# A change to a kernel

A Trainium2 kernel in raw Bass. Each change is traced through the code before it is run; then its result is given, and at the end why.

## The inputs

From the reference program:

~~~python
kernel_name = 'mk_gnn_ffn_d2_gnn_r16_ad7b88'
~~~

The reference program's inputs, by name, type and shape:

~~~text
x: float32 [6250, 256]
src: int32 [100000]
dst: int32 [100000]
edge_weight: float32 [100000]
L0_gnn_W: float32 [256, 256]
L0_gnn_bias: float32 [256]
L0_gnn_gamma: float32 [256]
L0_gnn_beta: float32 [256]
L0_ffn_attention_mask: float32 [8, 1, 1, 256]
L0_ffn_wr: float32 [256, 1]
L0_ffn_br: float32 [1]
L0_ffn_w1: float32 [256, 1024]
L0_ffn_b1: float32 [1024]
L0_ffn_w2: float32 [1024, 256]
L0_ffn_b2: float32 [256]
L1_gnn_W1: float32 [256, 256]
L1_gnn_b1: float32 [256]
L1_gnn_W2: float32 [256, 256]
L1_gnn_b2: float32 [256]
L1_gnn_eps: float32 [1]
L1_gnn_offset: float32 [256]
L1_gnn_scale: float32 [256]
L1_ffn_Wr: float32 [256, 8]
L1_ffn_br: float32 [8]
L1_ffn_ln_g: float32 [8, 256]
L1_ffn_ln_b: float32 [8, 256]
L1_ffn_W1: float32 [8, 256, 1024]
L1_ffn_b1: float32 [8, 1024]
L1_ffn_W2: float32 [8, 1024, 256]
L1_ffn_b2: float32 [8, 256]
~~~

## The kernel

This version passes the check below. Parts that the changes do not touch are left out, as marked.

~~~python
from contextlib import ExitStack, contextmanager
import concourse.bass as bass
from concourse import mybir
ALU = mybir.AluOpType
ACT = mybir.ActivationFunctionType
AX = mybir.AxisListType
F32 = mybir.dt.float32
I32 = mybir.dt.int32
U32 = mybir.dt.uint32
F32R = mybir.dt.float32r
P = 128
D = 256
KD = D // P
N = 6250
NT = -(-N // P)
NLAST = N - (NT - 1) * P
E = 100000
EJ = -(-E // P)
ETAIL = E - (P - 1) * EJ
NB = NT + 1
SORT_J = 23
SORT_STEPS = EJ // SORT_J
PER = 3
CHUNKS = -(-((E + NT * (P - 1)) // P + 1) // 32) * 32
REC = 4
GB = 16
GSEM = 4
STEPS = CHUNKS // GB
BANK = 512
GROUP = 7
GROUPS = NT // GROUP
TOPK = max(1, int(0.5 * N)) - 1
NE = 8
HM = 1024
MT = 2 * P
# ... lines 36 to 43 left out
    def __init__(self, engine, sem):
        self.engine, self.sem, self.base, self.n = engine, sem, 0, 0
# ... lines 46 to 57 left out
def wait(engine, sem, value):
    if not (isinstance(value, int) and value <= 0):
        engine.wait_ge(sem, value)
def build(nc, x, src, dst, edge_weight, g0_w, g0_bias, g0_gamma, g0_beta, f0_wr, f0_br, f0_w1, f0_b1, f0_w2, f0_b2,
          g1_w1, g1_b1, g1_w2, g1_b2, g1_eps, g1_offset, g1_scale, m_wr, m_br, m_g, m_b, m_w1, m_b1, m_w2, m_b2, out):
    dram = lambda name, shape, dt=F32: nc.dram_tensor(name, shape, dt, kind="Internal").ap()
    table = [dram("table0", (NT * P, D)), dram("table1", (NT * P, D))]
# ... lines 65 to 71 left out
    with ctx:
        def sem(name):
            return ctx.enter_context(nc.semaphore(name))
        def sb(name, shape, dt=F32, at=None):
            return (at or ctx).enter_context(nc.sbuf_tensor(name, shape, dt))
        s = Steps(nc.vector, sem("vector_step"))
        dma_open = sem("indirect_dma_open")
        psum = ctx.enter_context(nc.psum_tensor("psum", [P, 8, BANK], F32))
        X = sb("X", [P, NT + 1, D])
        ident = sb("ident", [P, P])
        columns = sb("columns", [P, P])
        before = sb("before", [P, P])
        ones = sb("ones", [P, P])
# ... lines 85 to 87 left out
        stats = sb("stats", [P, NT, 6])
# ... lines 89 to 102 left out
        def row(of, t):
            return of[:, bass.ds(t, 1), :].rearrange("p a d -> p (a d)")
        def group_rows(of, g):
            return of[:, bass.ts(g, GROUP), :]
        def each_group(body):
            for g in range(GROUPS):
                body(g, g, g > 0)
        def over_groups(engine, body):
            body(0, 0, False)
            body(1, 1, False)
            with engine.Fori(1, GROUPS // 2) as i:
                body(2 * i, 0, True)
                body(2 * i + 1, 1, True)
            body(GROUPS - 1, 0, True)
        def row_stats(dve, steps, rows):
            with steps.loop(0, GROUPS, 1) as g:
                for m in range(GROUP):
                    ins = dve.bn_stats(row(stats, g * GROUP + m), row(rows, g * GROUP + m))
                steps(ins)
            row_moments(dve, steps)
        def row_moments(dve, steps):
            mean, var = moments[:, :, 0], moments[:, :, 1]
            steps(dve.tensor_tensor(mean, stats[:, :, 1], stats[:, :, 4], ALU.add))
            steps(dve.tensor_scalar(mean, mean, 0.5, None, ALU.mult))
            steps(dve.tensor_tensor(rstd[:], stats[:, :, 1], stats[:, :, 4], ALU.subtract))
            steps(dve.scalar_tensor_tensor(rstd[:], rstd[:], 0.25, rstd[:], ALU.mult, ALU.mult))
            steps(dve.tensor_tensor(var, stats[:, :, 2], stats[:, :, 5], ALU.add))
            steps(dve.scalar_tensor_tensor(var, var, 1.0 / D, rstd[:], ALU.mult, ALU.add))
# ... lines 131 to 141 left out
        with ExitStack() as scope, nc.Block() as block:
# ... lines 143 to 150 left out
            count = here("count", [P, NB])
# ... lines 152 to 175 left out
            xt = here("xt", [P, PER, KD, P])
# ... lines 177 to 184 left out
            counted = sem("counted")
# ... lines 186 to 195 left out
            turned, turned_out = sem("h_turned"), sem("h_turned_out")
            made, made_out = sem("h_made"), sem("h_made_out")
            stored = [sem(f"h_stored{u}") for u in range(PER)]
            @block.sync
            def _(sp):
# ... lines 201 to 230 left out
            def _(pool):
# ... lines 232 to 248 left out
            def _(dve):
# ... lines 250 to 320 left out
            def _(act):
                def fill(k, u, reused):
                    if reused is not None:
                        act.wait_ge(scattered[u], reused)
                    at = bass.ts(k, SORT_J)
# ... lines 326 to 353 left out
            def _(pe):
                pe.wait_ge(consts_done, 1)
                pe.wait_ge(counted, NB)
                pe.matmul(psum[:, 0, 0:NB], before[:], count[:], start=True, stop=True).then_inc(totals, 1)
                pe.matmul(psum[:, 1, 0:NB], ones[:], count[:], start=True, stop=True).then_inc(totals, 1)
                pe.wait_ge(w0_loaded, 16)
                def tile(t, u, earlier):
# ... lines 361 to 365 left out
                    ins.then_inc(turned, 1)
                    pe.wait_ge(turned_out, t + 1)
                    if earlier is not None:
                        pe.wait_ge(made_out, earlier)
                    for k in range(KD):
                        ins = pe.matmul(psum[:, 2 + PER + u, 0:D], xt[:, u, k, :], w0[:, k, :], start=k == 0, stop=k == KD - 1)
                    ins.then_inc(made, 1)
                for t in range(PER):
                    tile(t, t, None)
                with pe.Fori(1, NT // PER) as i:
                    for u in range(PER):
                        tile(PER * i + u, u, PER * i + (u + 1 - PER))
# ... lines 378 to 397 stand in the diff
            def load(self, sp):
                sp.dma_start(self.w1[:], g1_w1.rearrange("(k p) n -> p k n", p=P)).then_inc(self.loaded, 16)
                sp.dma_start(self.w2[:], g1_w2.rearrange("(k p) n -> p k n", p=P)).then_inc(self.loaded, 16)
                sp.dma_start(self.b1[:], g1_b1).then_inc(self.loaded, 16)
# ... lines 402 to 428 stand in the diff
            def steps_of(self, dve, k, done):
# ... lines 430 to 447 stand in the diff
                done(dve.reciprocal(self.root[:], self.root[:]))
                done(dve.scalar_tensor_tensor(row(X, t), self.centred[:], self.root[:, 0:1], row(X, t), ALU.mult, ALU.add))
            def add_offset(self, dve):
                dve.wait_ge(self.loaded, self.LOADS * 16)
                for g in range(GROUPS):
                    ins = dve.tensor_tensor(group_rows(X, g), group_rows(X, g), self.offset[:].unsqueeze(1).to_broadcast([P, GROUP, D]),
                                            ALU.add)
                s(ins)
        def order_finishes(dve):
            chunk_tile_n = chunk_tile[0:1, 0:CHUNKS].rearrange("a (n g) -> a n g", g=GB)[:, :, 0]
            s(dve.tensor_copy(complete[:], chunk_tile_n))
            s(dve.memset(complete[:, 0:1], 0.0))
            s(dve.memset(finished[:, 0:1], 0.0))
            s(dve.tensor_tensor_scan(finished[:, 1:], ones[0:1, 0:STEPS], complete[:], 0.0, ALU.add, ALU.min))
# ... lines 462 to 473 stand in the diff
                got = here("got", [P, 2, GB, D])
# ... lines 475 to 495 stand in the diff
                    sp.dma_start(rec[:, GB:CHUNKS, :], by_chunk[:, GB:CHUNKS, :]).then_inc(rec_in, 16)
                    if through_mlp:
                        tiles_of.load(sp)
                @block.gpsimd
                def _(pool):
                    for n in range(STEPS):
                        u = n % 2
                        if n < 2:
# ... lines 504 to 510 stand in the diff
                                    got[:, u, j, :], None, rows,
                                    bass.IndirectOffsetOnAxis(ap=rec[:, n * GB + j, 0:1].bitcast(U32), axis=0)
                                ).then_inc(gathered[u][g], 16)
                @block.vector
                def _(dve):
                    def make_routes(n, g):
# ... lines 517 to 522 left out
                        ins.then_inc(routed, 1)
                    def add_sums(n, g):
                        first = n * GB + g * GSEM
                        _, tiles = nc.values_load_multi_w_load_instructions(
                            chunk_tile[0:1, first:first + GSEM], engines=(mybir.EngineType.DVE,), min_val=0, max_val=NT - 1,
                            skip_runtime_bounds_check_because="the map is clamped to the tiles")
                        if n + 1 < STEPS:
# ... lines 530 to 624 stand in the diff
                self.ready, self.turned, self.out = sem(name + "ring_ready"), sem(name + "turned"), sem(name + "turned_out")
            def normalise(self, dve, g, u):
                for m in range(GROUP):
                    ins = normalise_tile(dve, self.ring[:, u, m, :], X, g * GROUP + m)
                ins.then_inc(self.ready, 1)
            def turn(self, pe, g, u, m, again):
                if m == 0:
                    pe.wait_ge(self.ready, g + 1)
                if again:
                    pe.wait_ge(self.out, g * GROUP + (m + 1 - GROUP))
                for k in range(KD):
                    ins = pe.transpose(psum[:, m, k * P:(k + 1) * P], self.ring[:, u, m, k * P:(k + 1) * P], ident[:])
                ins.then_inc(self.turned, 1)
        class TokenWeights:
            def __init__(self, scope):
                here = lambda what, shape, dt=F32: sb("f0_" + what, shape, dt, scope)
                self.ht = here("ht", [P, HB * MT])
                self.w1_hi, self.w1_lo = here("w1_hi", [P, KD * HB * P], F32R), here("w1_lo", [P, KD * HB * P], F32R)
                self.w2, self.w2_hi = here("w2", [P, HB * D]), here("w2_hi", [P, HB * D], F32R)
                self.w2_lo = here("w2_lo", [P, HB * D], F32R)
                self.b1, self.b2, self.b2_hi = here("b1", [P, HB]), here("b2", [1, D]), here("b2_hi", [1, D], F32R)
                self.b2_lo, self.ones_r = here("b2_lo", [1, D], F32R), here("ones_r", [1, P], F32R)
                self.loaded, self.high, self.low = sem("f0_weights"), sem("f0_weights_hi"), sem("f0_weights_lo")
            def load(self, sp):
                sp.dma_start(self.ht[:].rearrange("p (k n) -> p k n", k=KD), f0_w1.rearrange("(k p) n -> p k n", p=P)).then_inc(self.loaded, 16)
                sp.dma_start(self.w2[:].rearrange("p (k n) -> p k n", k=HB), f0_w2.rearrange("(k p) n -> p k n", p=P)).then_inc(self.loaded, 16)
                sp.dma_start(self.b1[:], f0_b1).then_inc(self.loaded, 16)
                sp.dma_start(self.b2[:], f0_b2.rearrange("(a n) -> a n", a=1)).then_inc(self.loaded, 16)
            def split_high(self, act):
                act.wait_ge(self.loaded, 64)
                act.copy(self.w1_hi[:], self.ht[:]).then_inc(self.high, 1)
                act.copy(self.w2_hi[:], self.w2[:]).then_inc(self.high, 1)
                act.copy(self.b2_hi[:], self.b2[:]).then_inc(self.high, 1)
                act.copy(self.ones_r[:], ones[0:1, :]).then_inc(self.high, 1)
            def split_low(self, pool):
                pool.wait_ge(self.high, 4)
                pool.tensor_tensor(self.w1_lo[:], self.ht[:], self.w1_hi[:], ALU.subtract).then_inc(self.low, 1)
                pool.tensor_tensor(self.w2_lo[:], self.w2[:], self.w2_hi[:], ALU.subtract).then_inc(self.low, 1)
                pool.tensor_tensor(self.b2_lo[:], self.b2[:], self.b2_hi[:], ALU.subtract).then_inc(self.low, 1)
        HB = HM // P
        assert f0_w1.shape[1] == HM
        token_scope = ctx.enter_context(ExitStack())
        token = TokenWeights(token_scope)
        with ExitStack() as scope, nc.Block() as block:
            here = lambda what, shape, dt=F32: sb("bn_" + what, shape, dt, scope)
# ... lines 670 to 682 stand in the diff
                for to, of in ((gamma, g0_gamma), (beta, g0_beta), (bias, g0_bias)):
                    sp.dma_start(to[:], of).then_inc(params, 16)
                sp.dma_start(wr[:], f0_wr.partition_broadcast(P)).then_inc(params, 16)
                sp.dma_start(f0_br_row[:], f0_br.partition_broadcast(P)).then_inc(params, 16)
                token.load(sp)
                sp.wait_ge(params, 80)
            @block.scalar
# ... lines 690 to 704 stand in the diff
                        act.wait_ge(turn.turned, g * GROUP + (m + 1))
                        act.copy(AT[:, :, bass.ds((g * GROUP + m) * P, P)], psum[:, m, 0:D].rearrange("p (k n) -> p k n", k=KD)
                                 ).then_inc(turn.out, 1)
                over_groups(act, turn_out)
            @block.gpsimd
            def _(pool):
                token.split_low(pool)
                def residual(g, u, again):
                    pool.wait_ge(turn.ready, g + 1)
                    pool.tensor_tensor(group_rows(X, g), group_rows(X, g), turn.ring[:, u, :, :], ALU.add).then_inc(ring_used, 1)
# ... lines 715 to 730 stand in the diff
            def _(dve):
                for k in range(KD):
                    ins = dve.bn_aggr(node_moments[:, k, :], node_stats[:, k, 0:NT, :].rearrange("p i s -> p (i s)"))
                s(ins)
                dve.wait_ge(params, 80)
                dve.tensor_scalar(root[:], node_moments[:, :, 1], 1e-5, None, ALU.add).then_inc(var_ready, 1)
                s(dve.tensor_tensor(shift[:], node_moments[:, :, 0], bias[:], ALU.add))
                s(dve.tensor_tensor(shift[:], bias[:], shift[:], ALU.subtract))
                dve.wait_ge(root_ready, 2)
# ... lines 740 to 754 stand in the diff
                        dve.wait_ge(turn.turned, g * GROUP - GROUP)
                        dve.wait_ge(ring_used, g - 1)
                    turn.normalise(dve, g, u)
                    dve.wait_ge(turn.ready, g + 1)
                    dve.tensor_tensor(scored[:], turn.ring[:, u, :, :], wr[:].unsqueeze(1).to_broadcast([P, GROUP, D]),
                                      ALU.mult).then_inc(score_step, 1)
                    dve.wait_ge(score_step, 2 * g + 1)
                    dve.tensor_reduce(wgt[:, bass.ts(g, GROUP)], scored[:], AX.X, ALU.add).then_inc(score_step, 1)
# ... lines 763 to 765 left out
        class TopK:
            STEPS = 36
            def __init__(self, scope):
# ... lines 769 to 776 left out
                self.counted, self.counted_all, self.done = sem("topk_counted"), sem("topk_all"), sem("topk_done")
            def product(self, pe, n):
                if not isinstance(n, int) or n < 34:
                    pe.wait_ge(self.counted, n + 1)
# ... lines 781 to 785 left out
            def search(self, dve, s):
# ... lines 787 to 789 left out
                counted, counted_all = self.counted, self.counted_all
# ... lines 791 to 837 left out
        with ExitStack() as scope, nc.Block() as block:
            here = lambda what, shape, dt=F32: sb("f0_" + what, shape, dt, scope)
            ht, w1_hi, w1_lo, w2_hi, w2_lo = token.ht, token.w1_hi, token.w1_lo, token.w2_hi, token.w2_lo
            b1, b2_hi, b2_lo, ones_r = token.b1, token.b2_hi, token.b2_lo, token.ones_r
# ... lines 842 to 845 left out
            hid, hid_out, h_hi, h_split = sem("f0_hid"), sem("f0_hid_out"), sem("f0_h_hi"), sem("f0_h_split")
            made, made_out = sem("f0_made"), sem("f0_made_out")
            QUARTER = HB * MT // 4
# ... lines 849 to 851 left out
            def rounds(engine, start, work):
                def at(n, u):
# ... lines 854 to 871 left out
            def _(pe):
# ... lines 873 to 899 left out
            def _(act):
                def work(n, searching, part):
# ... lines 902 to 905 left out
                    if part(1):
                        m, u = part(1)
                        wait(act, made, 2 * (m - 1))
                        for q in range(4):
                            wait(act, h_split, 4 * (m - 1) + (q + 1))
                            for b in range(q * HB // 4, (q + 1) * HB // 4):
                                act.wait_ge(hid, m * HB + (b + 1))
                                act.activation(ht[:, b * MT:(b + 1) * MT], psum[:, 1 + b % 4, 0:MT], ACT.Gelu_apprx_tanh,
                                               bias=b1[:, b:b + 1]).then_inc(hid_out, 1)
                            of = slice(q * QUARTER, (q + 1) * QUARTER)
# ... lines 916 to 926 left out
            def _(pool):
                def work(n, searching, part):
# ... lines 929 to 933 left out
                    if part(1):
                        m, u = part(1)
                        for q in range(4):
                            of = slice(q * QUARTER, (q + 1) * QUARTER)
# ... lines 938 to 941 left out
            def _(dve):
                topk.search(dve, s)
                with s.loop(0, GROUPS, 2) as g:
                    for m in range(GROUP):
                        t = g * GROUP + m
                        own = row(X, t).rearrange("p (k n) -> p k n", k=KD)
                        dve.wait_ge(made_out, t + 1)
# ... lines 949 to 955 left out
        with ExitStack() as scope, nc.Block() as block:
            eps1 = sb("eps1", [P, 1], at=scope)
            eps_in, eps_ready = sem("t1_eps_in"), sem("t1_eps_ready")
            stored = sem("t1_stored")
            turn = Turn("t1_", scope, GROUPS)
            table_rows = table[1].rearrange("(t p) d -> p t d", p=P)
            @block.sync
            def _(sp):
                sp.dma_start(eps1[:], g1_eps.partition_broadcast(P)).then_inc(eps_in, 16)
                def store(g, u, again):
                    sp.wait_ge(turn.ready, g + 1)
                    sp.dma_start(table_rows[:, bass.ts(g, GROUP), :], turn.ring[:, u, :, :]).then_inc(stored, 16)
                each_group(store)
                sp.wait_ge(stored, 16 * GROUPS)
                sp.wait_ge(eps_in, 16)
            @block.scalar
# ... lines 972 to 994 stand in the diff
            C = 2 * NT
            wr, br = here("wr", [P, KD, NE]), here("br", [P, NE])
            xr = here("xr", [P, GROUP, D])
            root2 = here("root2", [P, NT])
            logit, work, work2 = here("logit", [P, NT, NE]), here("work", [P, NT, NE]), here("work2", [P, NT, NE])
# ... lines 1000 to 1009 left out
            at = here("at", [P, C, NE])
# ... lines 1011 to 1017 left out
            turn = Turn("r_", scope, GROUPS)
# ... lines 1019 to 1026 left out
            def _(sp):
# ... lines 1028 to 1043 left out
            def _(act):
# ... lines 1045 to 1047 left out
                def turn_out(g, u, again):
                    for m in range(GROUP):
                        act.wait_ge(turn.turned, g * GROUP + (m + 1))
                        if again or u:
                            act.wait_ge(scored, g * GROUP + (m + 1 - GROUP))
                        act.copy(xr[:, m, :], psum[:, m, 0:D]).then_inc(turn.out, 1)
# ... lines 1054 to 1060 left out
            def _(pe):
# ... lines 1062 to 1089 left out
            def _(dve):
# ... lines 1091 to 1174 left out
        with ExitStack() as scope, nc.Block() as block:
            here = lambda what, shape, dt=F32: sb("e_" + what, shape, dt, scope)
            w1, w2 = here("w1", [P, KD * HM]), here("w2", [P, HB * D])
            w1_hi, w1_lo = here("w1_hi", [P, 2, KD * HM], F32R), here("w1_lo", [P, 2, KD * HM], F32R)
            w2_hi, w2_lo = here("w2_hi", [P, 2, HB * D], F32R), here("w2_lo", [P, 2, HB * D], F32R)
            gain, shift = here("gain", [P, NE, KD]), here("shift", [P, NE, KD])
            b1, b2 = here("b1", [P, NE, HB]), here("b2", [P, NE, D])
            nodes = here("nodes", [P, 2, 2], I32)
            rows = here("rows", [P, 2, 2, D])
            xt = here("xt", [P, KD * MT])
# ... lines 1185 to 1193 left out
            turned, x_ready = sem("e_turned"), sem("e_x_ready")
            hid, hid_out, h_split = sem("e_hid"), sem("e_hid_out"), sem("e_h_split")
            made, made_out = sem("e_made"), sem("e_made_out")
            stored = [sem("e_stored0"), sem("e_stored1")]
            QUARTER = HB * MT // 4
            def rounds(engine, start, work, loop=None):
                def at(n, u, left):
# ... lines 1201 to 1219 left out
            def _(sp):
# ... lines 1221 to 1237 left out
            def _(pool):
# ... lines 1239 to 1256 left out
            def _(pe):
# ... lines 1258 to 1363 left out
        RING = 2 * GROUP
# ... lines 1365 to 1370 left out
            def _(pool):
                for c in range(2 * NT):
                    if c >= RING:
                        pool.wait_ge(added, c - RING + 1)
                    pool.indirect_dma_start(got[:, c % RING, :], None, slots_out,
                                            bass.IndirectOffsetOnAxis(ap=slot[:, c:c + 1].bitcast(U32), axis=0)
                                            ).then_inc(fetched[c % RING // 2], 16)
            @block.vector
            def _(dve):
                with dve.Fori(0, NT // GROUP) as g:
                    for r in range(RING):
                        own = X[:, bass.ds(g * GROUP + r // 2, 1), :].rearrange("p a d -> p (a d)")
                        if r % 2 == 0:
                            dve.wait_ge(fetched[r // 2], (g + 1) * 32)
                        else:
                            dve.wait_ge(added, g * RING + r)
                        dve.scalar_tensor_tensor(own, got[:, r, :], share[:, bass.ds(g * GROUP + r // 2, 1), r % 2], own,
                                                 ALU.mult, ALU.add).then_inc(added, 1)
            @block.sync
            def _(sp):
                with sp.Fori(0, GROUPS - 1) as g:
                    sp.wait_ge(added, (g + 1) * RING)
                    sp.dma_start(by_node(out)[:, bass.ts(g, GROUP), :], group_rows(X, g)).then_inc(stored, 16)
                sp.wait_ge(added, 2 * NT)
                sp.dma_start(by_node(out)[:, NT - GROUP:NT - 1, :], X[:, NT - GROUP:NT - 1, :]).then_inc(stored, 16)
                sp.dma_start(out[(NT - 1) * P:N, :], X[0:NLAST, NT - 1, :]).then_inc(stored, 16)
                sp.wait_ge(stored, 16 * (GROUPS + 1))
# ... lines 1398 to 1427 left out
~~~

## The check

Each version is built for the chip and then run in the instruction-level simulator with its race detector on. The run must end, and the outputs must be finite and agree with the reference within bounds. A version can fail by a data race, a semaphore race, a deadlock, NaN or inf, wrong values, a read of memory that it has not written, or a refusal by the build. The simulator fills memory that was never written with NaN and refuses most reads of bytes that still belong to an earlier tile.

## Change 1, to the kernel above

~~~diff
--- before.py
+++ after.py
@@ -378,20 +378,49 @@
                 tile(NT - 1, 0, NT - PER)
         graph = ctx.enter_context(ExitStack())
         AT = sb("AT", [P, KD, UNITS * MT], at=graph)
+        A = AT[:].rearrange("p k n -> p (k n)").rearrange("p (t d) -> p t d", d=D)
         node_stats = sb("node_stats", [P, KD, NT + 1, 6], at=graph)
         complete = sb("complete", [1, STEPS], at=graph)
         finished = sb("finished", [1, STEPS + 1], at=graph)
-        finish_tile = sb("finish_tile", [1, STEPS + 3], I32, at=graph)
+        finish_tile = sb("finish_tile", [1, STEPS + 4], I32, at=graph)
+        class FinishedTile:
+            def __init__(self, here, name):
+                self.rows = here("rows", [P, D])
+                self.staged, self.turned = sem(name + "staged"), sem(name + "tile_turned")
+            def stage(self, act, k, t):
+                wait(act, self.turned, k)
+                act.copy(self.rows[:], row(A, t)).then_inc(self.staged, 1)
+            def turn(self, pe, k, bank_free, times):
+                wait(pe, bank_free, times)
+                pe.wait_ge(self.staged, k + 1)
+                for i in range(KD):
+                    ins = pe.transpose(psum[:, 7, i * P:(i + 1) * P], self.rows[:, i * P:(i + 1) * P], ident[:])
+                ins.then_inc(self.turned, 1)
+        class NodeStats:
+            def __init__(self, here):
+                self.tile = FinishedTile(here, "g0_")
+                self.counted = sem("g0_counted")
+            def turn(self, pe, k):
+                self.tile.turn(pe, k, self.counted, k)
+            def count(self, dve, k, t, nodes=P):
+                dve.wait_ge(self.tile.turned, k + 1)
+                for i in range(KD):
+                    ins = dve.bn_stats(node_stats[:, i, bass.ds(t, 1), :].rearrange("p a s -> p (a s)"),
+                                       psum[:, 7, i * P:i * P + nodes])
+                ins.then_inc(self.counted, 1)
         class GraphTiles:
             LOADS = 6
             PER_TILE = 5
             def __init__(self, here):
+                self.tile = FinishedTile(here, "g1_")
                 self.w1, self.w2 = here("w1", [P, KD, D]), here("w2", [P, KD, D])
                 self.b1, self.b2 = here("b1", [P, KD]), here("b2", [1, D])
                 self.offset, self.scale = here("offset", [P, D]), here("scale", [P, D])
-                self.hidden, self.centred = here("hidden", [P, KD, P]), here("centred", [P, D])
-                self.stat, self.mean_var, self.root = here("stat", [P, KD, 6]), here("mean_var", [P, 2]), here("root", [P, 1])
+                self.xt, self.hidden = here("xt", [P, KD, P]), here("hidden", [P, KD, P])
+                self.result, self.centred = here("result", [P, D]), here("centred", [P, D])
+                self.stat, self.mean_var, self.root = here("stat", [P, 6]), here("mean_var", [P, 2]), here("root", [P, 1])
                 self.loaded = sem("g1_params")
+                self.xt_out = sem("g1_xt_out")
                 self.hid, self.hid_out, self.made, self.made_out = (sem("g1_" + w) for w in ("hid", "hid_out", "made", "made_out"))
                 self.var_ready, self.root_ready = sem("g1_var"), sem("g1_root")
                 self.step, self.stat_open = sem("g1_tile_step"), sem("g1_stat_open")
@@ -402,27 +431,31 @@
                 sp.dma_start(self.b2[:], g1_b2.rearrange("(a n) -> a n", a=1)).then_inc(self.loaded, 16)
                 sp.dma_start(self.offset[:], g1_offset.partition_broadcast(P)).then_inc(self.loaded, 16)
                 sp.dma_start(self.scale[:], g1_scale.partition_broadcast(P)).then_inc(self.loaded, 16)
-            def result(self, t):
-                return AT[:, :, bass.ts(t, P)]
-            def first_product(self, pe, k, t):
-                wait(pe, self.made_out, k)
+            def turn(self, pe, k):
+                self.tile.turn(pe, k, self.made_out, k)
+            def keep_turned(self, act, k):
+                act.wait_ge(self.tile.turned, k + 1)
+                act.copy(self.xt[:].rearrange("p k n -> p (k n)"), psum[:, 7, 0:D]).then_inc(self.xt_out, 1)
+            def first_product(self, pe, k):
+                pe.wait_ge(self.xt_out, k + 1)
                 for b in range(KD):
                     for i in range(KD):
-                        ins = pe.matmul(psum[:, 7, b * P:(b + 1) * P], self.w1[:, i, b * P:(b + 1) * P],
-                                        AT[:, i, bass.ts(t, P)], start=i == 0, stop=i == KD - 1)
+                        ins = pe.matmul(psum[:, 7, D + b * P:D + (b + 1) * P], self.w1[:, i, b * P:(b + 1) * P],
+                                        self.xt[:, i, :], start=i == 0, stop=i == KD - 1)
                 ins.then_inc(self.hid, 1)
+            def hide(self, act, k):
+                act.wait_ge(self.hid, k + 1)
+                for b in range(KD):
+                    act.activation(self.hidden[:, b, :], psum[:, 7, D + b * P:D + (b + 1) * P], ACT.Relu,
+                                   bias=self.b1[:, b:b + 1]).then_inc(self.hid_out, 1)
             def second_product(self, pe, k):
                 pe.wait_ge(self.hid_out, KD * k + KD)
                 for b in range(KD):
-                    pe.matmul(psum[:, 7, D:2 * D], self.hidden[:, b, :], self.w2[:, b, :], start=b == 0, stop=False)
-                pe.matmul(psum[:, 7, D:2 * D], ones[0:1, :], self.b2[:], start=False, stop=True).then_inc(self.made, 1)
-            def functions(self, act, k, t):
-                act.wait_ge(self.hid, k + 1)
-                for b in range(KD):
-                    act.activation(self.hidden[:, b, :], psum[:, 7, b * P:(b + 1) * P], ACT.Relu,
-                                   bias=self.b1[:, b:b + 1]).then_inc(self.hid_out, 1)
+                    pe.matmul(psum[:, 7, 0:D], self.hidden[:, b, :], self.w2[:, b, :], start=b == 0, stop=False)
+                pe.matmul(psum[:, 7, 0:D], ones[0:1, :], self.b2[:], start=False, stop=True).then_inc(self.made, 1)
+            def keep_result(self, act, k):
                 act.wait_ge(self.made, k + 1)
-                act.activation(self.result(t), psum[:, 7, D:2 * D].rearrange("p (k n) -> p k n", k=KD), ACT.Relu).then_inc(self.made_out, 1)
+                act.activation(self.result[:], psum[:, 7, 0:D], ACT.Relu).then_inc(self.made_out, 1)
             def root_of(self, act, k):
                 act.wait_ge(self.var_ready, k + 1)
                 act.activation(self.root[:], self.root[:], ACT.Sqrt).then_inc(self.root_ready, 1)
@@ -430,18 +463,15 @@
                 steps = Steps(dve, self.step)
                 steps.base = k * self.PER_TILE + done
                 return steps
-            def centre(self, dve, k, t):
+            def centre(self, dve, k):
                 done = self.steps_of(dve, k, 0)
-                halves = lambda a: a.rearrange("p (k n) -> p k n", k=KD)
                 dve.wait_ge(self.made_out, k + 1)
-                for i in range(KD):
-                    ins = dve.bn_stats(self.stat[:, i, :], AT[:, i, bass.ts(t, P)])
-                done(ins)
+                done(dve.bn_stats(self.stat[:], self.result[:]))
                 dve.sem_inc(self.stat_open, 1)
-                done(dve.bn_aggr(self.mean_var[:], self.stat[:].rearrange("p k s -> p (k s)")))
+                done(dve.bn_aggr(self.mean_var[:], self.stat[:]))
+                done(dve.scalar_tensor_tensor(self.centred[:], self.result[:], self.mean_var[:, 0:1], self.scale[:],
+                                              ALU.subtract, ALU.mult))
                 dve.tensor_scalar(self.root[:], self.mean_var[:, 1:2], 1e-10, None, ALU.add).then_inc(self.var_ready, 1)
-                done(dve.scalar_tensor_tensor(halves(self.centred[:]), self.result(t), self.mean_var[:, 0:1], halves(self.scale[:]),
-                                              ALU.subtract, ALU.mult))
             def add(self, dve, k, t):
                 done = self.steps_of(dve, k, 3)
                 dve.wait_ge(self.root_ready, k + 1)
@@ -462,12 +492,15 @@
             s(dve.tensor_tensor(complete[:], finished[:, 1:], finished[:, 0:STEPS], ALU.subtract))
             s(dve.scalar_tensor_tensor(complete[:], finished[:, 0:STEPS], -float(NT), complete[:], ALU.add, ALU.mult))
             s(dve.tensor_scalar(finish_tile[:, 0:STEPS], complete[:], float(NT), None, ALU.add))
-            s(dve.tensor_copy(finish_tile[:, STEPS:STEPS + 1], finished[:, STEPS:STEPS + 1]))
-            s(dve.tensor_scalar(finish_tile[:, STEPS + 1:STEPS + 2], finished[:, STEPS:STEPS + 1], float(NT - 2), None, ALU.min))
-            s(dve.tensor_scalar(finish_tile[:, STEPS + 2:STEPS + 3], finished[:, STEPS:STEPS + 1], -1.0, float(STEPS - 1),
-                                ALU.mult, ALU.add))
-        def aggregate(rows, name, banks, through_mlp):
-            since = [next(d for d in range(1, 2 * GB + 1) if banks[(c - d) % (2 * GB)] == banks[c]) for c in range(2 * GB)]
+            last = finished[:, STEPS:STEPS + 1]
+            for at, up_to in ((STEPS, NT - 1), (STEPS + 2, NT - 2)):
+                s(dve.tensor_scalar(last, last, float(up_to), None, ALU.min))
+                s(dve.tensor_copy(finish_tile[:, at:at + 1], last))
+                s(dve.tensor_scalar(finish_tile[:, at + 1:at + 2], last, -1.0, float(STEPS - 1), ALU.mult, ALU.add))
+        def aggregate(rows, name, through_mlp):
+            BANKS = 7
+            GROUPS_OF = GB // GSEM
+            FINISHES = STEPS - 1
             with ExitStack() as scope, nc.Block() as block:
                 here = lambda what, shape, dt=F32: sb(name + what, shape, dt, scope)
                 rec = here("rec", [P, CHUNKS, REC], I32)
@@ -475,21 +508,23 @@
                 route = here("route", [P, 2, GB, P])
                 added = sem(name + "added")
                 first_rec_in, rec_in = sem(name + "first_rec_in"), sem(name + "rec_in")
-                gathered = [[sem(name + f"gathered{u}{g}") for g in range(GB // GSEM)] for u in range(2)]
-                routed, summed = sem(name + "routed"), sem(name + "summed")
-                order_ready = sem(name + "order")
+                gathered = [[sem(name + f"gathered{u}{g}") for g in range(GROUPS_OF)] for u in range(2)]
+                routed, pairs_summed = sem(name + "routed"), sem(name + "pairs_summed")
                 by_chunk = records.rearrange("(q c) f -> q c f", q=P)
-                tiles_of = GraphTiles(here) if through_mlp else None
-                GROUPS_OF = GB // GSEM
-                FINISHES = STEPS - 1
-                def tile_to_finish(n, *engines):
-                    return nc.values_load(finish_tile[0:1, n:n + 1], engines=engines, min_val=0, max_val=NT,
+                tiles_of = GraphTiles(here) if through_mlp else NodeStats(here)
+                def sums_of(c):
+                    return psum[:, c // 2 % BANKS, c % 2 * D:(c % 2 + 1) * D]
+                def tile_to_finish(n, engine):
+                    return nc.values_load(finish_tile[0:1, n:n + 1], engines=(engine,), min_val=0, max_val=NT,
                                           skip_runtime_bounds_check_because="the order is clamped to the tiles")
                 def left_over(engine, body):
-                    first_left = engine.value_load(finish_tile[0:1, STEPS:STEPS + 1], min_val=0, max_val=NT - 1)
-                    ahead = engine.value_load(finish_tile[0:1, STEPS + 2:STEPS + 3], min_val=FINISHES - (NT - 1), max_val=FINISHES)
-                    with engine.Fori(first_left, NT) as t:
+                    end = NT if through_mlp else NT - 1
+                    at = STEPS if through_mlp else STEPS + 2
+                    first_left = engine.value_load(finish_tile[0:1, at:at + 1], min_val=0, max_val=end - 1)
+                    ahead = engine.value_load(finish_tile[0:1, at + 1:at + 2], min_val=FINISHES - (end - 1), max_val=FINISHES)
+                    with engine.Fori(first_left, end) as t:
                         body(t + ahead, t)
+                    return ahead + (NT - 1)
                 @block.sync
                 def _(sp):
                     sp.dma_start(rec[:, 0:GB, :], by_chunk[:, 0:GB, :]).then_inc(first_rec_in, 16)
@@ -504,7 +539,7 @@
                             pool.wait_ge(rec_in if n else first_rec_in, 16)
                         for g in range(GROUPS_OF):
                             if n >= 2:
-                                pool.wait_ge(summed, (n - 2) * GB + (g + 1) * GSEM)
+                                pool.wait_ge(pairs_summed, ((n - 2) * GB + (g + 1) * GSEM) // 2)
                             pool.sem_inc(dma_open, 1)
                             for j in range(g * GSEM, (g + 1) * GSEM):
                                 pool.indirect_dma_start(
@@ -530,95 +565,101 @@
                             make_routes(n + 1, g)
                         for j in range(GSEM):
                             c = first + j
-                            to = AT[:, :, bass.ts(tiles[j], P)]
+                            to = row(A, tiles[j])
                             if j % 2 == 0:
-                                dve.wait_ge(summed, c + 2)
+                                dve.wait_ge(pairs_summed, c // 2 + 1)
                             dve.wait_ge(added, c + 1)
-                            dve.tensor_tensor(to, to, psum[:, banks[c % (2 * GB)], 0:D].rearrange("p (k n) -> p k n", k=KD),
-                                              ALU.add).then_inc(added, 1)
+                            dve.tensor_tensor(to, to, sums_of(c), ALU.add).then_inc(added, 1)
                     for g in range(GROUPS_OF):
                         make_routes(0, g)
                     if through_mlp:
                         tiles_of.add_offset(dve)
                     else:
                         order_finishes(dve)
-                        for k in range(KD):
-                            s(dve.memset(AT[:, k, :], 0.0))
-                    dve.engine_nop().then_inc(order_ready, 1)
+                        s(dve.memset(A, 0.0))
                     dve.engine_nop().then_inc(added, 1)
                     for n in range(STEPS):
                         for g in range(GROUPS_OF):
                             add_sums(n, g)
-                            if n >= 1 and g == 0 and not through_mlp:
-                                node_stats_of(dve, tile_to_finish(n, mybir.EngineType.DVE))
-                            if n >= 2 and g == 0 and through_mlp:
-                                t = tile_to_finish(n - 1, mybir.EngineType.DVE)
-                                tiles_of.centre(dve, n - 2, t)
-                            if n >= 2 and g == 2 and through_mlp:
-                                tiles_of.add(dve, n - 2, t)
+                            if not through_mlp and n >= 1 and g == 3:
+                                tiles_of.count(dve, n - 1, tile_to_finish(n, mybir.EngineType.DVE))
+                            if through_mlp and n >= 2 and g == 1:
+                                tiles_of.centre(dve, n - 2)
+                            if through_mlp and n >= 3 and g == 0:
+                                tiles_of.add(dve, n - 3, tile_to_finish(n - 2, mybir.EngineType.DVE))
                     if through_mlp:
-                        t = tile_to_finish(STEPS - 1, mybir.EngineType.DVE)
-                        tiles_of.centre(dve, FINISHES - 1, t)
-                        tiles_of.add(dve, FINISHES - 1, t)
+                        tiles_of.add(dve, FINISHES - 2, tile_to_finish(STEPS - 2, mybir.EngineType.DVE))
+                        tiles_of.centre(dve, FINISHES - 1)
+                        tiles_of.add(dve, FINISHES - 1, tile_to_finish(STEPS - 1, mybir.EngineType.DVE))
                         def finish(k, t):
-                            tiles_of.centre(dve, k, t)
+                            tiles_of.centre(dve, k)
                             tiles_of.add(dve, k, t)
                         left_over(dve, finish)
                     else:
-                        dve.wait_ge(added, CHUNKS + 1)
-                        first_left = dve.value_load(finish_tile[0:1, STEPS + 1:STEPS + 2], min_val=0, max_val=NT - 2)
-                        with dve.Fori(first_left, NT - 1) as t:
-                            node_stats_of(dve, t)
-                        node_stats_of(dve, NT - 1, NLAST)
+                        last = left_over(dve, lambda k, t: tiles_of.count(dve, k, t))
+                        tiles_of.count(dve, last, NT - 1, NLAST)
                 @block.tensor
                 def _(pe):
                     if through_mlp:
                         pe.wait_ge(tiles_of.loaded, tiles_of.LOADS * 16)
                     for n in range(STEPS):
                         u = n % 2
-                        if through_mlp and n >= 1:
-                            t = tile_to_finish(n, mybir.EngineType.PE)
                         for g in range(GROUPS_OF):
                             pe.wait_ge(routed, n * GROUPS_OF + g + 1)
                             pe.wait_ge(gathered[u][g], (n // 2 + 1) * (16 * GSEM))
                             for j in range(g * GSEM, (g + 1) * GSEM):
-                                c = u * GB + j
-                                if n * GB + j >= since[c]:
-                                    pe.wait_ge(added, n * GB + j + 2 - since[c])
-                                for k in range(KD):
-                                    ins = pe.matmul(psum[:, banks[c], k * P:(k + 1) * P], got[:, u, j, k * P:(k + 1) * P],
-                                                    route[:, u, j, :], start=True, stop=True)
-                                ins.then_inc(summed, 1)
-                            if through_mlp and n >= 1 and g == 1:
-                                pe.wait_ge(added, n * GB + 1)
-                                tiles_of.first_product(pe, n - 1, t)
-                            if through_mlp and n >= 1 and g == 2:
-                                tiles_of.second_product(pe, n - 1)
+                                c = n * GB + j
+                                if c % 2 == 0 and c >= 2 * BANKS:
+                                    pe.wait_ge(added, c - 2 * BANKS + 3)
+                                ins = pe.matmul(sums_of(c), route[:, u, j, :], got[:, u, j, :], start=True, stop=True)
+                                if c % 2 == 1:
+                                    ins.then_inc(pairs_summed, 1)
+                            if through_mlp and n >= 2 and g == 0:
+                                tiles_of.second_product(pe, n - 2)
+                            if n >= 1 and g == 1:
+                                tiles_of.turn(pe, n - 1)
+                            if through_mlp and n >= 1 and g == 3:
+                                tiles_of.first_product(pe, n - 1)
                     if through_mlp:
-                        pe.wait_ge(added, CHUNKS + 1)
+                        tiles_of.second_product(pe, FINISHES - 1)
                         def products(k, t):
-                            tiles_of.first_product(pe, k, t)
+                            tiles_of.turn(pe, k)
+                            tiles_of.first_product(pe, k)
                             tiles_of.second_product(pe, k)
                         left_over(pe, products)
-                if through_mlp:
-                    @block.scalar
-                    def _(act):
+                    else:
+                        last = left_over(pe, lambda k, t: tiles_of.turn(pe, k))
+                        tiles_of.turn(pe, last)
+                @block.scalar
+                def _(act):
+                    if through_mlp:
                         act.wait_ge(tiles_of.loaded, tiles_of.LOADS * 16)
-                        for n in range(1, STEPS):
-                            t = tile_to_finish(n, mybir.EngineType.Activation)
+                    for n in range(1, STEPS):
+                        act.wait_ge(added, n * GB + 1)
+                        t = tile_to_finish(n, mybir.EngineType.Activation)
+                        tiles_of.tile.stage(act, n - 1, t)
+                        if through_mlp:
+                            if n >= 2:
+                                tiles_of.keep_result(act, n - 2)
+                            tiles_of.keep_turned(act, n - 1)
                             if n >= 2:
                                 tiles_of.root_of(act, n - 2)
-                            tiles_of.functions(act, n - 1, t)
+                            tiles_of.hide(act, n - 1)
+                    act.wait_ge(added, CHUNKS + 1)
+                    if through_mlp:
+                        tiles_of.keep_result(act, FINISHES - 1)
                         tiles_of.root_of(act, FINISHES - 1)
                         def finish(k, t):
-                            tiles_of.functions(act, k, t)
+                            tiles_of.tile.stage(act, k, t)
+                            tiles_of.keep_turned(act, k)
+                            tiles_of.hide(act, k)
+                            tiles_of.keep_result(act, k)
                             tiles_of.root_of(act, k)
                         left_over(act, finish)
-        def node_stats_of(dve, t, nodes=P):
-            for k in range(KD):
-                dve.bn_stats(node_stats[:, k, bass.ds(t, 1), :].rearrange("p a s -> p (a s)"),
-                             AT[:, k, bass.ds(t * P, nodes)])
-        aggregate(table[0], "g0_", [c % 8 for c in range(2 * GB)], False)
+                    else:
+                        last = left_over(act, lambda k, t: tiles_of.tile.stage(act, k, t))
+                        tiles_of.tile.stage(act, last, NT - 1)
+        aggregate(table[0], "g0_", False)
         class Turn:
             def __init__(self, name, scope, groups=2):
                 self.ring = sb(name + "ring", [P, groups, GROUP, D], at=scope)
@@ -670,13 +711,12 @@
             node_moments = here("node_moments", [P, KD, 2])
             gamma, beta, bias = here("gamma", [P, KD]), here("beta", [P, KD]), here("bias", [P, KD])
             gain, shift, root = here("gain", [P, KD]), here("shift", [P, KD]), here("root", [P, KD])
-            active = here("active", [P, 2, KD, GROUP * P])
+            diagonal = here("diagonal", [P, 2, KD, P])
             wr = here("wr", [P, D])
             scored = here("scored", [P, GROUP, D])
             turn = Turn("ln1_", scope)
             params = sem("bn_params")
-            coef_ready = sem("bn_coef")
-            activated, back, taken = sem("bn_activated"), sem("bn_back"), sem("bn_taken")
+            diagonal_ready, coef_rows = sem("bn_diagonal"), sem("bn_coef_rows")
             ring_used, score_step = sem("ln1_used"), sem("ln1_score_step")
             @block.sync
             def _(sp):
@@ -690,15 +730,7 @@
             def _(act):
                 act.wait_ge(var_ready, 2)
                 act.activation(root[:], root[:], ACT.Sqrt).then_inc(root_ready, 1)
-                act.wait_ge(coef_ready, 1)
-                def activate(g, u, again):
-                    if again:
-                        act.wait_ge(back, g * GROUP - GROUP)
-                    for k in range(KD):
-                        act.activation(active[:, u, k, :], AT[:, k, bass.ts(g, GROUP * P)], ACT.Relu,
-                                       bias=shift[:, k:k + 1], scale=gain[:, k:k + 1]).then_inc(activated, 1)
                 token.split_high(act)
-                over_groups(act, activate)
                 row_root(act, 3)
                 def turn_out(g, u, again):
                     for m in range(GROUP):
@@ -715,16 +747,12 @@
                 over_groups(pool, residual)
             @block.tensor
             def _(pe):
-                def turn_back(g, u, again):
-                    pe.wait_ge(activated, KD * (g + 1))
-                    for m in range(GROUP):
-                        if again or u:
-                            pe.wait_ge(taken, g * GROUP + (m + 1 - GROUP))
-                        for k in range(KD):
-                            ins = pe.transpose(psum[:, m, k * P:(k + 1) * P], active[:, u, k, m * P:(m + 1) * P], ident[:])
-                        ins.then_inc(back, 1)
-                over_groups(pe, turn_back)
-                pe.wait_ge(taken, NT)
+                pe.wait_ge(diagonal_ready, 1)
+                for v in range(2):
+                    for k in range(KD):
+                        ins = pe.matmul(psum[:, 7, v * D + k * P:v * D + (k + 1) * P], ones[:], diagonal[:, v, k, :],
+                                        start=True, stop=True)
+                ins.then_inc(coef_rows, 1)
                 pe.wait_ge(params, 80)
                 over_groups(pe, lambda g, u, again: [turn.turn(pe, g, u, m, u or again) for m in range(GROUP)])
             @block.vector
@@ -740,15 +768,22 @@
                 s(dve.reciprocal(gain[:], root[:]))
                 s(dve.tensor_tensor(gain[:], gain[:], gamma[:], ALU.mult))
                 s(dve.tensor_tensor(shift[:], shift[:], gain[:], ALU.mult))
-                dve.tensor_tensor(shift[:], shift[:], beta[:], ALU.add).then_inc(coef_ready, 1)
-                def residual(g, u, again):
+                s(dve.tensor_tensor(shift[:], shift[:], beta[:], ALU.add))
+                for v, of in enumerate((gain, shift)):
+                    for k in range(KD):
+                        ins = dve.tensor_scalar(diagonal[:, v, k, :], ident[:], of[:, k:k + 1], None, ALU.mult)
+                ins.then_inc(diagonal_ready, 1)
+                dve.wait_ge(coef_rows, 1)
+                gain_row, shift_row = (psum[:, 7, v * D:(v + 1) * D].unsqueeze(1).to_broadcast([P, GROUP, D]) for v in range(2))
+                for g in range(GROUPS):
+                    h, own = A[:, g * GROUP:(g + 1) * GROUP, :], X[:, g * GROUP:(g + 1) * GROUP, :]
+                    s(dve.tensor_tensor(h, h, gain_row, ALU.mult))
+                    s(dve.tensor_tensor(h, h, shift_row, ALU.add))
+                    s(dve.scalar_tensor_tensor(own, h, 0.0, own, ALU.max, ALU.add))
                     for m in range(GROUP):
-                        dve.wait_ge(back, g * GROUP + (m + 1))
-                        own = row(X, g * GROUP + m)
-                        dve.tensor_tensor(own, own, psum[:, m, 0:D], ALU.add).then_inc(taken, 1)
-                over_groups(dve, residual)
-                dve.wait_ge(taken, NT)
-                row_stats(dve, s, X)
+                        ins = dve.bn_stats(row(stats, g * GROUP + m), row(X, g * GROUP + m))
+                    s(ins)
+                row_moments(dve, s)
                 row_rstd(dve, s, 1e-5, 3)
                 def normalise(g, u, again):
                     if again:
@@ -972,23 +1007,17 @@
             def _(act):
                 row_root(act, 4)
                 act.wait_ge(eps_ready, 1)
-                def turn_out(g, u, again):
-                    for m in range(GROUP):
-                        act.wait_ge(turn.turned, g * GROUP + (m + 1))
-                        act.activation(AT[:, :, bass.ts(g * GROUP + m, P)], psum[:, m, 0:D].rearrange("p (k n) -> p k n", k=KD),
-                                       ACT.Copy, scale=eps1[:, 0:1]).then_inc(turn.out, 1)
-                each_group(turn_out)
-            @block.tensor
-            def _(pe):
-                each_group(lambda g, u, again: [turn.turn(pe, g, u, m, again) for m in range(GROUP)])
+                def keep_own(g, u, again):
+                    act.wait_ge(turn.ready, g + 1)
+                    act.activation(A[:, g * GROUP:(g + 1) * GROUP, :], turn.ring[:, u, :, :], ACT.Copy, scale=eps1[:, 0:1])
+                each_group(keep_own)
             @block.vector
             def _(dve):
                 dve.wait_ge(eps_in, 16)
                 dve.tensor_scalar(eps1[:], eps1[:], 1.0, None, ALU.add).then_inc(eps_ready, 1)
                 row_rstd(dve, s, 1e-5, 4)
                 each_group(lambda g, u, again: turn.normalise(dve, g, u))
-        seven = [c for turn_length in (6, 6, 6, 7, 7) for c in range(turn_length)]
-        aggregate(table[1], "g1_", seven, True)
+        aggregate(table[1], "g1_", True)
         graph.close()
         with ExitStack() as scope, nc.Block() as block:
             here = lambda what, shape, dt=F32: sb("r_" + what, shape, dt, scope)
~~~

### Trace

1. Hunks in order.
- Graph scope: a view `A` of `AT` as [P, t, D]; `finish_tile` grows to STEPS+4; new `FinishedTile`, `NodeStats`; `GraphTiles` gains `xt`, `result`, `xt_out`, smaller `stat`; PSUM bank 7 holds x and result in 0:D, hidden in D:2D.
- `order_finishes`: two clamped starts and offsets.
- `aggregate`: 7 banks with two chunks each, operands swapped, `pairs_summed` replaces `summed`, new PE/ACT/DVE schedule.
- Batch norm block: `diagonal`, bank 7, `coef_rows`; the transpose back is gone.
- t1 block: `keep_own` writes `A`; PE part gone.

2. Sizes. N=6250 gives NT=49, NLAST=106. CHUNKS: 106223//128=829, +1=830, rounded to 832. STEPS=52, FINISHES=51. `tile_to_finish` can give t=49. `UNITS` is left out, but the old code indexed `AT[:, k, bass.ds(t * P, nodes)]` at t=49, so each k holds at least 6400 elements, and `A` has at least 50 rows of 256. Row 49 exists.

3. Orientation. `pe.matmul(sums_of(c), route[:, u, j, :], got[:, u, j, :], ...)` computes lhsT.T @ rhs: route [edges, nodes] transposed times got [edges, D], so [nodes, D]. This matches `to = row(A, tiles[j])`. The output is 256 fp32 columns, half a bank. The second half's start=True clears only bits of the bank; the first half is complete and is never accumulated on, so its data stays.

4. Is a bank overwritten early? Chunk c uses bank c//2 % 7, so c and c+14 share one. `added` is 1 after the nop and c+2 after chunk c. At c=14 PE waits for 3: chunks 0 and 1 are added. At c=830 it waits for 819, which is chunk 817 added, the odd chunk of the previous pair. DVE waits `pairs_summed >= c // 2 + 1`, so both halves are written before either is read. No collision in banks 0 to 6.

5. `got` reuse: Pool at n=2, g=0 waits for 2 pairs, chunks 0 to 3; at n=51, g=3 it waits for 400 pairs, 800 chunks, steps 0 to 49. Right. `route`: the body of `make_routes` is left out; step n+1's routes are made after DVE has passed every `pairs_summed` wait of step n-1, the slot's last reader.

6. Finish order. `finished[n+1]=min(finished[n]+1, first tile of step n)`, so at most 48. A tile handed out at step n is below the first tile of step n; its chunks are all in earlier steps. ACT waits `added >= n*GB+1`, which is 17 at n=1: chunk 15 added. So `stage` reads a complete row. The finish map itself is written before the nop that raises `added` to 1, so ACT's loads follow it; PE has waited on `added` long before `left_over`.

7. Leftovers. `finish_tile[52]`=min(count,48), [53]=51 less that; [54]=min(count,47), [55]=51 less that; 56 entries suffice. First k is t+ahead=51, following in-loop k 0..50. For g0 the loop ends at t=47 and `ahead + 48` is the next k. If count is 48, tile 47's statistics are written twice with equal values. For g1 the clamp never bites, so no tile is added to X twice. Declared ranges 3..51 and 4..51 hold.

8. g0 bank 7. `turn` waits `counted >= k` and `staged >= k+1`; `count` waits `turned >= k+1`; `stage` waits `turned >= k`. At n=1: staged 1, turned 1, DVE count(0) after g=3. At n=51, turn(50) needs counted 50, from DVE at n=50, g=3. Nothing waits backwards. `bn_stats` reads PSUM from VectorE, a legal read; the last uses 106 columns.

9. g1 bank 7. second_product(k) writes 0:D after hid_out(k), which follows hid(k) and xt_out(k), so x has been read. turn(k+1) waits made_out k+1, so the result has been read. first_product(k+1) follows second_product(k), which waited on both hidden halves. Each ACT read lies between PE's increment and PE's next wait, so PE and ACT do not meet in bank 7. This is the case the Trainium skill's PSUM page warns of: any two engines in one bank and quadrant, even on disjoint columns.

10. SBUF reuse in g1. `result`: keep_result(k+1) comes after ACT's root_of(k), which waits `var_ready >= k+1`; that increment now follows the `centred` product, the last reader of `result`. With no other wait added in `keep_result`, moving it was needed and is done. `hidden`: keep_result(k) waited on `made` before hide(k+1). `xt`: hide(k) waited on `hid` before keep_turned(k+1). `rows`: `turned`. `centred` and `root`: DVE runs add(k) before centre(k+1): at n=4, add(1) after g0, centre(2) after g1; after the loop add(49), centre(50), add(50). Step counts stay 3+2=5=PER_TILE. The tile for add(k) is finish_tile[k+1]: n-2 for k=n-3, correct.

11. Does g1 deadlock? At step n, PE second_product(n-2) needs hide(n-2), which needs ACT's root_of(n-3), which needs DVE centre(n-3) at step n-1 after g1. That needs PE's sums of step n-1, g1, already issued before, and keep_result(n-3), from second_product(n-3) at step n-1, g0. PE's g0 at step n waits at most for chunk 16(n-1)+5, added before that centre. For n=2 the conditional parts are absent or at k=0. ACT at n needs DVE through step n-1, which needs ACT only through n-1. At the end second_product(50) needs hide(50), from ACT n=51. No cycle.

12. Dummy row 49 of `A` in g1: `keep_own` leaves it. It was zeroed by `memset(A, 0.0)`, and ln1's `turn_out` may write AT[k=1, 6144..6271] into it; both finite. Nothing writes it during the `g1_` pass.

13. Batch norm. `diagonal` is ident times the column; ones.T @ diagonal puts of[n,k] in every row. DVE waits `coef_rows`; gain_row is the sole PSUM input per instruction. Removed waits `back`, `taken`, `activated`, `coef_ready` belong to the removed transposes. Could PE's next turns hit bank 7 under DVE's reads? They use banks m=0..6. ACT's later writes to `AT` follow ready, hence all reads of `A`. `max(h,0)+own` is the ReLU residual, then `bn_stats` after `s`.

14. t1: `keep_own` waits ready g+1; the ring has GROUPS slots, so none is reused. Its writes meet DVE in the next Block, the same boundary that the old `AT` writes relied on, since nobody there waited on the last `turn.out`.

15. Space: g1 adds about 3 KiB, g0 1 KiB, and batch norm drops 14336 B for 2048 B. The full total cannot be formed; nothing printed suggests the limit is near. Semaphores grow by about two.

16. Weighing: no fault followed from any printed line. The riskiest access is bank 7, shared by PE, ACT and DVE for x, hidden and result; `wait(pe, bank_free, times)` with `made_out` or `counted`, together with `xt_out` and `hid_out`, closes it. The version is expected to pass.

Verdict before the run: it passes the check (chance of passing: 86 in 100).

### Result

The version passed the check. It also gave the right result on a Trainium2 chip.

## Why change 1 passed

A near version read memory that it had not written, or went out of bounds:

~~~text
RuntimeError: Attempt to read data for sbuf tensor finish_tile (id: 63) accessed memory that's potentially conflicting with
  - zero (line 76, 
~~~

From that version to this one:

~~~diff
--- before.py
+++ after.py
@@ -455,5 +455,4 @@
                 pe.matmul(psum[:, 7, 0:D], ones[0:1, :], self.b2[:], start=False, stop=True).then_inc(self.made, 1)
             def keep_result(self, act, k):
-                wait(act, self.step, k * self.PER_TILE - 2)
                 act.wait_ge(self.made, k + 1)
                 act.activation(self.result[:], psum[:, 7, 0:D], ACT.Relu).then_inc(self.made_out, 1)
@@ -471,7 +470,7 @@
                 dve.sem_inc(self.stat_open, 1)
                 done(dve.bn_aggr(self.mean_var[:], self.stat[:]))
-                dve.tensor_scalar(self.root[:], self.mean_var[:, 1:2], 1e-10, None, ALU.add).then_inc(self.var_ready, 1)
                 done(dve.scalar_tensor_tensor(self.centred[:], self.result[:], self.mean_var[:, 0:1], self.scale[:],
                                               ALU.subtract, ALU.mult))
+                dve.tensor_scalar(self.root[:], self.mean_var[:, 1:2], 1e-10, None, ALU.add).then_inc(self.var_ready, 1)
             def add(self, dve, k, t):
                 done = self.steps_of(dve, k, 3)
@@ -637,6 +636,6 @@
                         act.wait_ge(tiles_of.loaded, tiles_of.LOADS * 16)
                     for n in range(1, STEPS):
+                        act.wait_ge(added, n * GB + 1)
                         t = tile_to_finish(n, mybir.EngineType.Activation)
-                        act.wait_ge(added, n * GB + 1)
                         tiles_of.tile.stage(act, n - 1, t)
                         if through_mlp:
~~~

The place most easily broken is the new ACT work in the first `aggregate`. `order_finishes` on DVE writes `finish_tile` there, and ACT loads tile numbers from it. Nothing orders ACT's first load after those writes except `added`.

In the passing version `act.wait_ge(added, n * GB + 1)` stands before `tile_to_finish(n, mybir.EngineType.Activation)`. At n=1 it asks for 17. The nop issued after `order_finishes` and the memset gives 1, and chunks 0 to 15 give the other 16. So the map is written before ACT's first load, and the row to stage is complete.

The near version has the same two lines in the opposite order. At n=1 ACT then loads `finish_tile` with no wait at all in the `g0_` pass, before DVE has written it. The message names `finish_tile` as the tensor read. The entry for the other tensor, `zero`, is cut off after its line number. Index 1 lies inside `finish_tile`, so the read is not out of bounds: its bytes had not yet been written as `finish_tile`. The other two differences, in `keep_result` and `centre`, do not touch `finish_tile`.

In the passing kernel before the change, ACT took part only under `through_mlp`, a pass that starts after the map was written. Only DVE loaded it in the first pass, after its own `order_finishes`.

The deciding rule comes from the code and the skill pages: engines run independently, and inside one Block, with no barrier between, only a semaphore orders a load after another engine's write.

The trace in hindsight. The forecast was right. Step 6 decided it: the map "is written before the nop that raises `added` to 1, so ACT's loads follow it". That is the line order the near version lacks, though step 16 ranked bank 7 as riskiest.

Step 11 is false in "ACT at n needs DVE through step n-1, which needs ACT only through n-1". `root_of(act, n - 2)` at step n needs `centre(dve, n - 2)`, which DVE issues at step n after g=1. That in turn needs ACT's `keep_result` of the same step, which ACT issues earlier, so no cycle follows.

Steps 5, 6, 10 and 13 lean on left-out `make_routes`, chunk map and `Steps` lines. The result settles the row 49, space and Block boundary doubts for this run.

To carry over. When an engine newly joins a phase and loads indices that another engine computes in that same phase, check that its semaphore wait stands before the load of the index, as well as before the use of the data it selects.
